# A change to a kernel

A Trainium2 kernel in raw Bass. Each change is traced through the code before it is run; then its result is given, and at the end why.

## The inputs

From the reference program:

~~~python
kernel_name = 'mk_pixart_seq_d1_seqx_r2_87c654'
~~~

The reference program's inputs, by name, type and shape:

~~~text
x: float32 [16, 224, 512]
cond_1024: float32 [16, 512]
ctx_1024: float32 [16, 750, 512]
L0_xcond_W_mod: float32 [512, 3072]
L0_xcond_b_mod: float32 [3072]
L0_xcond_W_qkv: float32 [512, 1536]
L0_xcond_b_qkv: float32 [1536]
L0_xcond_W_proj: float32 [512, 512]
L0_xcond_b_proj: float32 [512]
L0_xcond_W_qc: float32 [512, 512]
L0_xcond_b_qc: float32 [512]
L0_xcond_W_kvc: float32 [512, 1024]
L0_xcond_b_kvc: float32 [1024]
L0_xcond_W_cproj: float32 [512, 512]
L0_xcond_b_cproj: float32 [512]
L0_xcond_W_mlp1: float32 [512, 2048]
L0_xcond_b_mlp1: float32 [2048]
L0_xcond_W_mlp2: float32 [2048, 512]
L0_xcond_b_mlp2: float32 [512]
~~~

## The kernel

This version passes the check below. Parts that the changes do not touch are left out, as marked.

~~~python
from contextlib import ExitStack
import concourse.bass as bass
from concourse import mybir
ALU = mybir.AluOpType
ACT = mybir.ActivationFunctionType
F32 = mybir.dt.float32
F32R = mybir.dt.float32r
AX_X = mybir.AxisListType.X
P = 128
B, N, H = 16, 224, 512
S = 750
NH, HD = 16, 32
# ... lines 13 to 48 left out
def alloc(nc, ctx, phase):
    def sb(name, shape, dt=F32):
        return ctx.enter_context(nc.sbuf_tensor(f"{phase}_{name}", shape, dt))
    def ps(name, shape=(P, 512)):
        return ctx.enter_context(nc.psum_tensor(f"{phase}_{name}", list(shape), F32))
    sems = []
    def sem(name):
        sems.append(nc.alloc_semaphore(f"{phase}_{name}"))
        return sems[-1]
# ... lines 58 to 61 left out
    return sb, ps, sem
# ... lines 63 to 95 left out
        last = pool.memset(kst[j][TERMS * HD:TERMS * HD + 2].bitcast(F32), 1.0)
# ... lines 97 to 100 left out
def self_phase(nc, x, cond_t, w_mod, b_mod, w_qkv, b_qkv_t, w_proj, b_proj, w_qc, b_qc_t, gates, x1, qc, mod_t,
               context, w_kvc, b_kvc_t, wqkv, wqkv_raw, wkv, wkv_raw, c_in, seam, ident, neg_half, eps):
    with ExitStack() as ctx:
        sb, ps, sem = alloc(nc, ctx, "self")
# ... lines 105 to 127 left out
        psum = sb("psum", [QN, HPG + 1, N])
# ... lines 129 to 133 left out
        natq = [sb(f"natq_{s}", [P, KC, N], F32R) for s in "hl"]
# ... lines 135 to 141 left out
        seam.x_at, seam.kst_at, seam.qst_at, seam.qst_end = x_at, kst_at, qst_at, qst_end
        seam.free_at, seam.natq = prT_at, natq
        seam.room = Room(nc, "cross", prT_at, kst_at)
        seam.low = Room(nc, "cross", seam.spare_at, x_at)
        seam.kst = [room.take(f"kst{g}", [ROWS, HPG, S], F32R) for g, room in enumerate((seam.room, seam.low))]
        seam.qst = [seam.room.take(f"qst{g}", [ROWS, HPG, N], F32R) for g in range(2)]
        seam.nat_at = (qst_at - 4 * KC * S, qst_end - 4 * KC * S)
        seam.cT = [nc.alloc_sbuf_tensor_at(f"cross_cT_{s}", [P, KC, S], F32R, offset=at) for s, at in zip("hl", (x_at, kst_at))]
        seam.nat = [nc.alloc_sbuf_tensor_at(f"cross_nat_{s}", [P, KC, S], F32R, offset=at) for s, at in zip("hl", seam.nat_at)]
        seam.vt = nc.alloc_sbuf_tensor_at("cross_vt0", [SN, ST, H], F32, offset=qst_at)
        vt = sb("vt", [QN, 2, QT, H])
        ones = sb("ones", [QN, HD])
        ou = sb("ou", [P, N])
        nmax = sb("nmax", [QN, 2, HPG, QT])
# ... lines 156 to 161 stand in the diff
        ve1, ve2 = sb("ve1", [QN, QT]), sb("ve2", [QN, QT])
        rs1, rs2 = sb("rs1", [QN, QT]), sb("rs2", [QN, QT])
        nm1, nm2 = sb("nm1", [QN, QT]), sb("nm2", [QN, QT])
        st_c, mv_c = sb("st_c", [SN, ST, 6]), sb("mv_c", [SN, ST, 2])
        ve_c, rs_c, nm_c = sb("ve_c", [SN, ST]), sb("rs_c", [SN, ST]), sb("nm_c", [SN, ST])
        sc_ps = [ps(f"sc_ps{i}") for i in range(2)]
        st_ps = [ps(f"st_ps{i}") for i in range(2)]
        pj_ps = [ps(f"pj_ps{i}") for i in range(2)]
        tx_ps = ps("tx_ps")
        or_ps = ps("or_ps")
        R0 = 256
        x_loaded, res_loaded, gate_loaded = sem("x_loaded"), sem("res_loaded"), sem("gate_loaded")
        stats1, mvs1, vareps1, rstd1, nmr1, xhat1 = (sem(s) for s in ("stats1", "mvs1", "vareps1", "rstd1", "nmr1", "xhat1"))
        stats2, mvs2, vareps2, rstd2, nmr2, xhat2 = (sem(s) for s in ("stats2", "mvs2", "vareps2", "rstd2", "nmr2", "xhat2"))
        xT_ps, xT_v, xT_h, xT_l = sem("xT_ps"), sem("xT_v"), sem("xT_h"), sem("xT_l")
        k_ps, k_h, k_l = sem("k_ps"), sem("k_h"), sem("k_l")
        q_ps, q_h, q_l = sem("q_ps"), sem("q_h"), sem("q_l")
        c_ps, c_h, c_l = sem("c_ps"), sem("c_h"), sem("c_l")
        v_ps, v_done = sem("v_ps"), sem("v_done")
        k_stacked = [sem(f"k_stacked{p}") for p in range(2)]
        q_stacked = [sem(f"q_stacked{p}") for p in range(2)]
        first_q = [sem(f"first_q{j}") for j in range(HPG)]
        scored, maxed, m_h, m_ps, m_row, m_in = (sem(s) for s in ("scored", "maxed", "m_h", "m_ps", "m_row", "m_in"))
        turned, exped, p_summed, constant = (sem(s) for s in ("turned", "exped", "p_summed", "constant"))
# ... lines 186 to 205 left out
        MOD_BANK = (sc_ps[0], sc_ps[1], or_ps, pj_ps[1], pj_ps[0], pj_ps[1])
# ... lines 207 to 266 left out
        def tile_bank(o, t):
            return (st_ps + sc_ps)[t % 4] if o else pj_ps[t % 2]
# ... lines 269 to 272 left out
        def v_bank(t):
            return pj_ps[t % 2] if t in (2, 3) else sc_ps[t % 2]
# ... lines 275 to 289 left out
        def late(b, h, att, prv):
            if h >= LAG:
                return [(b, h - LAG)] if att else []
            return [(b.plus(-1), h - LAG + NH)] if prv else []
# ... lines 294 to 303 left out
        def _(sp):
# ... lines 305 to 331 left out
            def store_qc(b):
                sp.wait_ge(c_l, b.n(2, 2))
                for s in range(2):
                    sp.dma_start(qc[b.c, s].rearrange("(g p) n -> p g n", p=P), natq[s][:].bitcast(F32)).then_inc(qc_out, 16)
# ... lines 336 to 355 left out
            def body(b, att, nxt, prv, old):
# ... lines 357 to 382 left out
                if nxt:
                    stack(a, q_l, natq, qst, q_stacked, (0, 0, 1), early)
                if att:
                    place_maxima(b, 2)
                if nxt and b.c == 0:
                    stack(a, q_l, natq, qst, q_stacked, (0, 0, 1), range(2, HPG))
# ... lines 389 to 421 left out
            stack(Batch(0), q_l, natq, qst, q_stacked, (0, 0, 1))
# ... lines 423 to 425 left out
        def _(pe):
# ... lines 427 to 436 left out
            def channels(kind, o, c, m, w, first_chunk, src, done, halves=None):
                at = (first_chunk + m) * P
                for k in range(KC):
# ... lines 440 to 442 left out
                    last = product(pe, pj_ps[c][:, m * N:(m + 1) * N], (w[0][:, k, at:at + P], w[1][:, k, at:at + P]),
# ... lines 444 to 446 left out
            def tokens(kind, o, t, part, w, at, src, done):
                for k in range(2 * part, 2 * part + 2):
                    weights_ready(kind, t, part, o, k)
                    last = product(pe, pj_ps[t][0:QN, :], tuple(s[:, k, t * QN:(t + 1) * QN] for s in src),
# ... lines 451 to 588 left out
            def body(b, att, nxt, prv, old):
                for h in range(NH):
                    for o, l in late(b, h, att, prv):
# ... lines 592 to 622 left out
                    if b.c == 1 and h == 15:
                        pe.wait_ge(mlp_rows, 2)
                        turn_rows(pj_ps[1], lambda n, k: wm_mlp[0:B, n, 0, k * P:(k + 1) * P], mod_turned)
# ... lines 626 to 635 left out
            keep_warm(pe, pj_ps[0], ident, 16)
# ... lines 637 to 659 left out
        def _(dve):
# ... lines 661 to 673 left out
            def modulate(b, c):
# ... lines 675 to 678 left out
                for k in range(2):
                    m = 2 * c + k
                    last = dve.tensor_scalar(xv[:, m], bank[:, k * N:(k + 1) * N], mod_t[:, KC + m, b.c:b.c + 1],
                                             mod_t[:, m, b.c:b.c + 1], ALU.mult, ALU.add)
                last.then_inc(xT_v, 1)
            def lows(b, c, high, low, bias, first_chunk, dst):
                dve.wait_ge(high, b.n(2, c + 1))
                for m in range(2):
                    last = dve.scalar_tensor_tensor(out=dst[1][:, 2 * c + m], in0=pj_ps[c][:, m * N:(m + 1) * N],
                                                    scalar=bias[:, first_chunk + m:first_chunk + m + 1],
                                                    in1=dst[0][:, 2 * c + m].bitcast(F32), op0=ALU.add, op1=ALU.subtract)
                last.then_inc(low, 1)
            def add_bias(b, t):
# ... lines 692 to 695 left out
                dve.tensor_tensor(y[:, t], pj_ps[t][0:QN, :], bproj[:], ALU.add).then_inc(proj_done, 1)
            def low_o(b, g):
                dve.wait_ge(oT_h, b.n(KC, g + 1))
                dve.scalar_tensor_tensor(out=oT[1][:, g], in0=ou[:], scalar=bqkv[:, 2 * KC + g:2 * KC + g + 1],
                                         in1=oT[0][:, g].bitcast(F32), op0=ALU.add, op1=ALU.subtract).then_inc(oT_l, 1)
            def low_y(b, c):
                dve.wait_ge(yT_h, b.n(2, c + 1))
                dve.tensor_tensor(yT[1][:, 2 * c:2 * c + 2], tx_ps[:, 0:2 * N].rearrange("p (m n) -> p m n", m=2),
                                  yT[0][:, 2 * c:2 * c + 2].bitcast(F32), ALU.subtract).then_inc(yT_l, 1)
            def low_wkv(i):
                k, at = wkv_part(i)
                dve.wait_ge(wkv_h, i + 1)
                dve.tensor_tensor(wkv[1][:, k, at], wkv_raw[:, k, at], wkv[0][:, k, at].bitcast(F32), ALU.subtract).then_inc(wkv_l, 1)
# ... lines 709 to 720 left out
            def low_context(o, t):
# ... lines 722 to 725 left out
                dve.tensor_tensor(seam.cT[1][:, :, at], tile_bank(o, t)[:, 0:KC * SN].rearrange("p (k n) -> p k n", k=KC),
                                  seam.cT[0][:, :, at].bitcast(F32), ALU.subtract).then_inc(seam.cT_l, 1)
            def low_k(i):
                g, (c0, cn) = i // 2, KHALVES[i % 2]
                dve.wait_ge(seam.k_h, i + 1)
                dve.scalar_tensor_tensor(out=seam.nat[1][:, g, c0:c0 + cn], in0=k_bank(i)[:, 0:cn], scalar=seam.bkv[:, g:g + 1],
                                         in1=seam.nat[0][:, g, c0:c0 + cn].bitcast(F32), op0=ALU.add, op1=ALU.subtract).then_inc(seam.k_l, 1)
# ... lines 733 to 739 left out
            def split_maxima(b, g):
# ... lines 741 to 745 left out
                dve.tensor_tensor(mrow[1][:], turned, mrow[0][:].bitcast(F32), ALU.subtract).then_inc(m_row, 1)
# ... lines 747 to 753 left out
            def evict(kind, c, part, o):
                if kind == "k" and part == 1:
                    lows(o, c, k_h, k_l, bqkv, KC + 2 * c, nat)
                if kind == "q" and part == 1:
                    lows(o, c, q_h, q_l, bqs, 2 * c, natq)
                if kind == "c" and part == 1:
                    lows(o, c, c_h, c_l, bqcs, 2 * c, natq)
                if kind == "p" and part == 1:
                    add_bias(o, c)
            def body(b, att, nxt, prv, old):
                z, y2, far_b = b.plus(-1), b.plus(-2), b.plus(2)
                for h in range(NH):
                    if h % HPG == HPG - 1 and att:
                        split_maxima(b, h // HPG)
                    for f in fills(b, h, "kqcpv")[0:1]:
                        evict(*f)
# ... lines 770 to 773 left out
                    for f in fills(b, h, "kqcpv")[1:]:
                        evict(*f)
# ... lines 776 to 819 left out
            def low_w(i):
                raw, high, low, factor = CHUNKS[i]
                dve.wait_ge(w_h, i + 1)
                dve.scalar_tensor_tensor(out=low, in0=raw, scalar=factor, in1=high.bitcast(F32), op0=ALU.mult,
                                         op1=ALU.subtract).then_inc(w_l, 1)
            def first_rows(i, one):
                dve.wait_ge(mod_ps, i + 1)
                dve.scalar_tensor_tensor(out=vt[0:B, 0, i], in0=MOD_BANK[i][0:B, :], scalar=one, in1=bm[:, MOD[i] * H:(MOD[i] + 1) * H],
                                         op0=ALU.add, op1=ALU.add).then_inc(mod_rows, 1)
            def gate_rows(i):
                dve.wait_ge(mod_ps, i + 1)
                dve.wait_ge(bm_gates_in, 32)
                dve.tensor_tensor(wm_gates[0:B, i - 2, 0], MOD_BANK[i][0:B, :], bm_gates[i - 2][:], ALU.add).then_inc(rows_done, 1)
# ... lines 833 to 841 left out
            def keep_bias():
                dve.wait_ge(bm_turned, 1)
                dve.tensor_copy(bm_t[:, 0:KC], columns(st_ps[1])[:, 0:KC])
                dve.tensor_scalar(bm_t[:, KC:2 * KC], columns(st_ps[1])[:, KC:2 * KC], 1.0, None, ALU.add).then_inc(bm_kept, 1)
            def keep_modulation():
                dve.wait_ge(mod_turned, 2)
                dve.wait_ge(bm_kept, 1)
                dve.tensor_tensor(mod_t[:, 2 * KC:4 * KC], columns(pj_ps[1]), bm_t[:], ALU.add).then_inc(mod_done, 1)
            a = Batch(0)
            dve.wait_ge(exp_done, 1)
            dve.tensor_scalar(cond_d[:], cond_e[:], 1.0, None, ALU.add).then_inc(den_done, 1)
# ... lines 853 to 867 left out
            for c in range(2):
# ... lines 869 to 871 left out
                dve.tensor_tensor(xT[1][:, at], xv[:, at], xT[0][:, at].bitcast(F32), ALU.subtract).then_inc(xT_l, 1)
            dve.wait_ge(columns_in, 32)
            dve.tensor_scalar(bqs[:], bqkv[:, 0:KC], SCALE, None, ALU.mult)
            dve.tensor_scalar(bqcs[:], bqc[:], SCALE, None, ALU.mult).then_inc(bias_scaled, 1)
            dve.wait_ge(bias_scaled, 1)
            start = Batch(-1)
            for h in range(NH):
# ... lines 879 to 881 left out
                for f in fills(start, h, "kqcp"):
                    evict(*f)
# ... lines 884 to 888 left out
                    neg_mean(a.plus(1), mv1, rs1, nm1, rstd1, nmr1)
                if h in (7, 9):
                    modulate(a.plus(1), h // 2 - 3)
                if h == 8:
                    keep_bias()
            gate_rows(2)
            row_max(a, 0)
            bodies(body)
            last = Batch(B - 1)
            evict("c", 1, 1, last.plus(-1))
            low_y(last, 0)
            low_k(2 * KC - 1)
            low_y(last, 1)
            for t in range(ST - 1):
# ... lines 903 to 909 stand in the diff
                act.wait_ge(s_nmr, b.n(1, 1))
                act.activation(dst[:, t], src[:, t], ACT.Identity, bias=nm[:, t:t + 1], scale=rs[:, t:t + 1]).then_inc(s_out, 1)
            def high_wkv(i):
                k, at = wkv_part(i)
                act.wait_ge(wkv_in[i], 16)
                act.copy(wkv[0][:, k, at], wkv_raw[:, k, at]).then_inc(wkv_h, 1)
            def normalize_context(o, t):
                act.wait_ge(nmr_c, o + 1)
                act.activation(c_in[:, t], c_in[:, t], ACT.Identity, bias=nm_c[:, t:t + 1], scale=rs_c[:, t:t + 1]).then_inc(chat_c, 1)
            def high_context(o, t):
                act.wait_ge(seam.cT_ps, o * ST + t + 1)
                if o == 0 and t == 0:
                    act.wait_ge(v_ps, 2 * B)
                if o == 1 and t == 0:
# ... lines 924 to 937 left out
            def high_k(i):
# ... lines 939 to 943 left out
                act.activation(seam.nat[0][:, g, c0:c0 + cn], k_bank(i)[:, 0:cn], ACT.Identity, bias=seam.bkv[:, g:g + 1]).then_inc(seam.k_h, 1)
# ... lines 945 to 948 left out
            def highs(b, c, ready, high, bias, first_chunk, dst):
                act.wait_ge(ready, b.n(2, c + 1))
                for m in range(2):
                    last = act.activation(dst[0][:, 2 * c + m], pj_ps[c][:, m * N:(m + 1) * N], ACT.Identity,
                                          bias=bias[:, first_chunk + m:first_chunk + m + 1])
                last.then_inc(high, 1)
            def copy_v(b, t):
                act.wait_ge(v_ps, v_count(b, t))
                wait(act, pv_done, b.n(KC, -KC))
                act.copy(vt[:, b.par, t], pj_ps[t][0:QN, :]).then_inc(v_done, 1)
# ... lines 959 to 964 left out
            def high_o(b, g):
# ... lines 966 to 968 left out
                act.activation(oT[0][:, g], ou[:], ACT.Identity, bias=bqkv[:, 2 * KC + g:2 * KC + g + 1]).then_inc(oT_h, 1)
# ... lines 970 to 973 left out
            def evict(kind, c, part, o):
                if kind == "k" and part == 1:
                    if c == 0 and o.c == 0:
                        act.wait_ge(bias_scaled, 1)
                    if c == 0 and o.c > 0:
                        act.wait_ge(k_stacked[1 - o.par], o.plus(-1).pair(STACK, STACK))
                    highs(o, c, k_ps, k_h, bqkv, KC + 2 * c, nat)
                if kind == "q" and part == 1:
                    for j in range(HPG) if c == 0 and o.c == 1 else ():
                        act.wait_ge(first_q[j], 16 * TERMS)
                    if c == 0 and o.c > 1:
                        act.wait_ge(q_stacked[1 - o.par], q_count(o.plus(-1)))
                        wait(act, qc_out, o.n(32, -96))
                    highs(o, c, q_ps, q_h, bqs, 2 * c, natq)
                if kind == "c" and part == 1:
                    if c == 0:
                        near = min(o.c + 3, B - 1)
                        act.wait_ge(q_stacked[near % 2], q_count(Batch(near)))
                        wait(act, qc_out, o.n(32, 0))
                    highs(o, c, c_ps, c_h, bqcs, 2 * c, natq)
                if kind == "v" and part == 1:
                    copy_v(o, c)
            def body(b, att, nxt, prv, old):
                z, y2 = b.plus(-1), b.plus(-2)
                for h in range(NH):
                    for o, l in late(b, h, att, prv):
                        exps(o, l)
                    for f in fills(b, h, "kqvc"):
                        evict(*f)
# ... lines 1003 to 1036 left out
            def high_w(i):
                raw, high, _, factor = CHUNKS[i]
                act.wait_ge(w_in[i], 16)
                act.activation(high, raw, ACT.Identity, scale=factor).then_inc(w_h, 1)
# ... lines 1041 to 1052 left out
            for h in range(NH):
                for f in fills(start, h, "kqvc"):
                    evict(*f)
                if h in (3, 4):
                    apply_ln(a.plus(1), h - 3, x_in, x_in, rs1, nm1, nmr1, xhat1)
                if h in (13, 14):
                    high_x(a.plus(1), h - 13)
            bodies(body)
            last = Batch(B - 1)
            evict("c", 1, 1, last.plus(-1))
            highs_y(last, 0)
            high_k(2 * KC - 1)
            highs_y(last, 1)
            for t in range(ST - 1):
                high_context(1, t)
# ... lines 1068 to 1074 stand in the diff
                pool.wait_ge(s_mv, b.n(1, 1))
                pool.tensor_tensor(ve[:], mv[:, :, 1], eps[0:QN, 0:QT], ALU.add).then_inc(s_ve, 1)
                pool.wait_ge(s_ve, b.n(1, 1))
                pool.tensor_tensor(rs[:], ve[:], neg_half[0:QN, 0:QT], ALU.pow).then_inc(s_rstd, 1)
            def low_x(b, c):
                at = slice(2 * c, 2 * c + 2)
                pool.wait_ge(xT_h, b.n(2, c + 1))
                pool.tensor_tensor(xT[1][:, at], xv[:, at], xT[0][:, at].bitcast(F32), ALU.subtract).then_inc(xT_l, 1)
                pool.wait_ge(xT_l, b.n(2, c + 1))
            def sum_p(b, h):
                g, j = h // HPG, slot(h)
                pool.wait_ge(exped, b.n(NH, h + 1))
                wait(pool, sum_ps, b.n(KC, g if h % HPG else g - 1))
                wait(pool, p_summed, b.n(NH, h))
                pool.tensor_tensor(psum[:, j], prT[:, j, 0], prT[:, j, 1], ALU.add).then_inc(p_summed, 1)
            def residual(b, t):
# ... lines 1091 to 1093 left out
                pool.wait_ge(proj_done, b.n(2, t + 1))
                wait(pool, summed, b.n(2, t))
                pool.tensor_tensor(y[:, t], y[:, t], gate[:], ALU.mult).then_inc(gated, 1)
                pool.wait_ge(gated, b.n(2, t + 1))
                pool.tensor_tensor(y[:, t], y[:, t], x_res[:, t], ALU.add).then_inc(summed, 1)
            def inverse_std_context(o):
                pool.wait_ge(mvs_c, o + 1)
                wait(pool, chat_c, ST * o)
                pool.tensor_tensor(ve_c[:], mv_c[:, :, 1], eps[0:SN, 0:ST], ALU.add).then_inc(vareps_c, 1)
                pool.wait_ge(vareps_c, o + 1)
                pool.tensor_tensor(rs_c[:], ve_c[:], neg_half[0:SN, 0:ST], ALU.pow).then_inc(rstd_c, 1)
                pool.wait_ge(rstd_c, o + 1)
            def after_sums(b, h):
                wait(pool, p_summed, min(B * NH, b.n(NH, h + 1 - LAG)))
# ... lines 1108 to 1121 stand in the diff
                        low_x(far_b, 0)
                    if seam_step(b, h) in INVERSE_AT:
                        after_sums(b, h)
                        inverse_std_context(INVERSE_AT.index(seam_step(b, h)))
                    if h == 7 and far(b):
                        after_sums(b, h)
                        rstd(far_b, mv1, ve1, rs1, mvs1, vareps1, rstd1)
                        pool.wait_ge(rstd1, far_b.n(1, 1))
                    if b.c == B and h == 9:
                        pool.wait_ge(sum_ps, KC * B)
                        set_ones(pool, [seam.kst[0][:, j] for j in range(HPG)], seam.ones_set, 0)
                    if h in (12, 13) and prv:
                        after_sums(b, h)
                        residual(z, h - 12)
# ... lines 1136 to 1161 left out
BANKS = ("sc0", "sc1", "sc2", "even", "tr0", "tr1", "odd", "or")
# ... lines 1163 to 1167 left out
class First:
    def __init__(self, nc, sem, seam, low_at, wcp, mod_t, banks, pieces, x1, b_vc_t, b_cproj, b_mlp1_t):
# ... lines 1170 to 1190 left out
        self.turned = (banks[0], banks[1], banks[2], banks[6])
# ... lines 1192 to 1208 left out
def cross_phase(nc, ctx_in_dram, qc, o_dram, wkv, c_in, seam, pieces, ident, neg_half, eps, sems, banks, lead):
    sem = lambda name: sems(f"cross_{name}")
# ... lines 1211 to 1216 left out
    psum = seam.low.take("psum", [SN, HPG + 1, N])
# ... lines 1218 to 1236 left out
    lead.last = [prT[:, HPG], *(prT_last[:, j] for j in range(HPG - 1))]
    *sc_ps, even_ps, tr0_ps, tr1_ps, odd_ps, or_ps = banks
    tr_ps = (tr0_ps, tr1_ps)
    R0 = 256
    w_in = lead.w_in
    w_h, w_l, w1_l = lead.w_h, sem("w_l"), lead.w1_l
    c_loaded = [sem(f"c_loaded{t}") for t in range(ST)]
    stats_done, mvs, vareps, rstd, nmr, chat = (sem(s) for s in ("stats_done", "mvs", "vareps", "rstd", "nmr", "chat"))
    cT_ps, cT_h, cT_l = seam.cT_ps, seam.cT_h, seam.cT_l
    k_ps, k_h, k_l = seam.k_ps, seam.k_h, seam.k_l
    v_ps, v_done = seam.v_ps, seam.v_done
    k_stacked = seam.k_stacked + [sem(f"k_stacked{g}") for g in range(2, KC)]
    q_stacked = seam.q_stacked + [sem(f"q_stacked{g}") for g in range(2, KC)]
    k_last = sem("k_last")
# ... lines 1251 to 1256 stand in the diff
    UNITS = (((0, 0, SHALF[0], 0),), ((1, 0, SHALF[0], 0),), ((0, SHALF[0], SHALF[1], 0), (1, SHALF[0], SHALF[1], SHALF[1])))
    FILL = [[("k", 0, 0)], [("k", 0, 1)], [("k", 1, 0)], [("k", 1, 1)], [("k", 2, 0)], [("k", 2, 1)], [], [("v", 0)],
            [("k", 3, 0)], [("v", 1)], [("k", 3, 1), ("c", 0), ("c", 1)], [("v", 2), ("c", 2)], [("v", 3)], [("v", 4), ("c", 3)],
            [("c", 4)], [("v", 5), ("c", 5)]]
    PV_EARLY, TILE_EARLY = (6, 14), (("c", 0), ("c", 4))
    ORDER = [f for step in FILL for f in step]
    LAG = 6
    def last_step(b, h):
        return (b.c - (B - 1)) * NH + h
    CPROJ_AT = {11: 0, 12: 1, 13: 2, 14: 3}
    HIGH_O_AT, LOW_O_AT = {8: (2,), 9: (3,), 10: (0, 1)}, {8: (2,), 9: (3,), 10: (0, 1)}
    O_ORDER = (2, 3, 0, 1)
    HIGH_AT = {6: (0, 1), 7: (2, 3), 11: (4, 5), 12: (6, 7), 13: (8, 9), 14: (10, 11)}
# ... lines 1270 to 1317 left out
    def late(b, h, att, prv):
        if h >= LAG:
            return [(b, h - LAG)] if att else []
        return [(b.plus(-1), h - LAG + NH)] if prv else []
# ... lines 1322 to 1351 left out
    def sync(sp):
# ... lines 1353 to 1391 left out
        def body(b, att, nxt, prv):
            a = b.plus(1)
            for g in (2, 3, 0, 1):
# ... lines 1395 to 1401 left out
                    load_c(b.plus(3), t)
                if att:
                    place_maxima(b, (g + 2) % KC)
                if first(b) and g == 2:
                    stack_k(b, 3, range(2, HPG))
                if b.c == 1 and g == 1:
                    sp.dma_start(lead.bv[:], lead.b_vc_t).then_inc(lead.bv_in, 16)
                    sp.dma_start(lead.bcp[:], lead.b_cproj).then_inc(lead.bcp_in, 16)
                    sp.dma_start(lead.b1[:], lead.b_mlp1_t).then_inc(lead.b1_in, 16)
                if b.c == B - 1 and g == 3:
                    load_first_x()
                if b.c == B - 1:
                    load_pieces({2: range(0, 7), 3: range(7, 14), 0: range(14, len(pieces)), 1: ()}[g])
                for t in {0: (0, 1, 2), 1: (5,), 2: (), 3: ()}[g] if more(b) else ():
# ... lines 1416 to 1421 stand in the diff
        stack_k(Batch(0), 2)
        load_q(Batch(0), 3)
        sp.wait_ge(seam.qc_out, 32 * B)
        stack_k(Batch(0), 3, range(2))
        bodies(sp, body)
    def tensor(pe):
        def fill_(body_b, fill, halves=(0, 1)):
            kind, *where = fill
            b = body_b.plus(OF[kind])
            if 0 in halves:
                wait(pe, *bank_free(body_b, fill))
                wait(pe, m_row, body_b.n(KC, turns_before(fill)))
            if kind == "c":
                t, = where
# ... lines 1436 to 1465 left out
            if j == 0 and u == 0:
                pe.wait_ge(k_stacked[g], b.n(STACK, STACK // 2 if b.c == B - 1 and g == 3 else STACK))
            if j == 2 and u == 0 and b.c == B - 1 and g == 3:
                pe.wait_ge(k_last, STACK // 2)
                pe.wait_ge(q_stacked[g], b.n(QSTACK, QSTACK))
            wait(pe, maxed, b.n(NH * 3, h * 3 + u - 2))
            for t, c0, cn, at in UNITS[u]:
                last = pe.matmul(sc_ps[u][0:QN, at:at + cn], qst[g][0:TERMS * HD, j, t * QN:(t + 1) * QN],
                                 kst[g][j][0:TERMS * HD, c0:c0 + cn], start=True, stop=True)
            last.then_inc(scored[u], 1)
        def score_t(b, h, c):
            g, j = h // HPG, h % HPG
            if b.c == 0 and j == 0 and c == 0:
# ... lines 1479 to 1484 stand in the diff
                last = pe.matmul(bank(h, c)[0:SN, m * N:(m + 1) * N], kst[g][j][:, kt * SN:(kt + 1) * SN],
                                 qst[g][:, j, :], start=True, stop=True)
            last.then_inc(st_ps, 1)
        def pv(b, g):
            pe.wait_ge(exped, b.n(3 * NH, 3 * HPG * (g + 1)))
            if g == 0:
                pe.wait_ge(v_done, b.n(ST, ST))
            wait(pe, o_done, b.n(KC, g))
            for kt in range(ST):
                for j in range(HPG):
                    h = g * HPG + j
                    last = pe.matmul(or_ps[HD * j:HD * j + HD, 0:N], vt[b.par][:, kt, h * HD:h * HD + HD],
                                     prT[:, slot(h), kt], start=kt == 0, stop=kt == ST - 1)
# ... lines 1498 to 1548 left out
        def body(b, att, nxt, prv):
            a = b.plus(1)
            for h in range(NH):
                step = last_step(b, h)
                cproj_due, steady = CPROJ_AT.get(step), step < 0
                for o, l in late(b, h, att, prv):
# ... lines 1555 to 1563 left out
                for o, l in late(b, h, att, prv):
# ... lines 1565 to 1577 left out
                for o, l in late(b, h, att, prv):
# ... lines 1579 to 1602 left out
    def vector(dve):
# ... lines 1604 to 1620 left out
        def low(b, fill):
            kind, *where = fill
            at_b, b = b, b.plus(OF[kind])
            if kind == "c":
# ... lines 1625 to 1627 left out
                dve.tensor_tensor(cT[1][:, :, at], place(at_b, fill)[:, 0:KC * SN].rearrange("p (k n) -> p k n", k=KC),
                                  cT[0][:, :, at].bitcast(F32), ALU.subtract).then_inc(cT_l, 1)
            if kind == "k":
# ... lines 1631 to 1633 left out
                dve.scalar_tensor_tensor(out=nat[1][:, g, c0:c0 + cn], in0=place(at_b, fill)[:, 0:cn], scalar=bkv[:, g:g + 1],
                                         in1=nat[0][:, g, c0:c0 + cn].bitcast(F32), op0=ALU.add, op1=ALU.subtract).then_inc(k_l, 1)
# ... lines 1636 to 1643 left out
        def first_low_o(g):
            dve.wait_ge(lead.oT_h, O_ORDER.index(g) + 1)
            dve.scalar_tensor_tensor(out=lead.oT[1][:, g], in0=lead.o_raw[:, g], scalar=lead.bv[:, g:g + 1],
                                     in1=lead.oT[0][:, g].bitcast(F32), op0=ALU.add, op1=ALU.subtract).then_inc(lead.oT_l, 1)
        def first_residual(t):
            dve.wait_ge(lead.cp_ps, t + 1)
            dve.wait_ge(lead.x_biased, t + 1)
            dve.tensor_tensor(lead.x2[:, t], (even_ps, odd_ps)[t % 2][:], lead.x2[:, t], ALU.add).then_inc(lead.x2_done, 1)
# ... lines 1652 to 1660 left out
        def first_modulate(t):
            dve.wait_ge(lead.xT_ps, t + 1)
            for k in range(KC):
                for r0, r1, b in segments(t):
                    last = dve.tensor_scalar(lead.xv[k][:, t * P + r0:t * P + r1], lead.turned[t][:, k * P + r0:k * P + r1],
                                             lead.mod_t[:, KC + k, b:b + 1], lead.mod_t[:, k, b:b + 1], ALU.mult, ALU.add)
            last.then_inc(lead.xv_done, 1)
        def first_low_x():
            for k in range(KC):
                dve.wait_ge(lead.xT_h, k + 1)
                dve.tensor_tensor(lead.xT[1][:, k], lead.xv[k], lead.xT[0][:, k].bitcast(F32), ALU.subtract).then_inc(lead.xT_l, 1)
# ... lines 1672 to 1675 left out
        def split_maxima(b, g):
# ... lines 1677 to 1681 left out
            dve.tensor_tensor(mrow[1][:], turned, mrow[0][:].bitcast(F32), ALU.subtract).then_inc(m_row, 1)
# ... lines 1683 to 1717 left out
                    invert(o, g)
                for g in LOW_O_AT.get(step, ()):
                    first_low_o(g)
                if step in MODULATE_AT:
                    first_modulate(MODULATE_AT[step])
                if step == SPLIT_X_AT:
                    first_low_x()
                if far(b) and h in STATS_AT:
                    stats(b.plus(2), STATS_AT.index(h))
                if far(b) and h in (4, 9):
                    aggregate(b.plus(2), h // 6)
                if far(b) and h in (6, 10):
                    neg_mean(b.plus(2), h // 10)
# ... lines 1731 to 1736 stand in the diff
            if t % 3 == 0:
                act.wait_ge(nmr, here(b).n(2, t // 3 + 1))
            act.activation(c_in[:, t], c_in[:, t], ACT.Identity, bias=nm[:, t:t + 1], scale=rs[:, t:t + 1]).then_inc(chat, 1)
        def high(b, fill):
            kind, *where = fill
            at_b, b = b, b.plus(OF[kind])
            if kind == "c":
                t, = where
                act.wait_ge(cT_ps, b.n(ST, t + 1))
                wait(act, v_ps, b.n(ST, t + 1 - ST))
                wait(act, k_ps, b.n(2 * KC, 0 if t >= 4 else -1))
                act.copy(cT[0][:, :, t * SN:(t + 1) * SN], place(at_b, fill)[:, 0:KC * SN].rearrange("p (k n) -> p k n", k=KC)).then_inc(cT_h, 1)
            if kind == "k":
# ... lines 1750 to 1754 left out
                act.activation(nat[0][:, g, c0:c0 + cn], place(at_b, fill)[:, 0:cn], ACT.Identity, bias=bkv[:, g:g + 1]).then_inc(k_h, 1)
# ... lines 1756 to 1763 left out
        def first_high_o(g):
# ... lines 1765 to 1771 left out
            act.activation(lead.oT[0][:, g], lead.o_raw[:, g], ACT.Identity, bias=lead.bv[:, g:g + 1]).then_inc(lead.oT_h, 1)
        def first_ln(t):
            act.wait_ge(lead.nmr, t + 1)
            act.activation(lead.x2[:, GT + t], lead.x2[:, t], ACT.Identity, bias=lead.nm[:, t:t + 1],
# ... lines 1776 to 1795 left out
        def body(b, att, nxt, prv):
            for h in range(NH):
                for c in range(ST // 2):
# ... lines 1799 to 1802 left out
                    for o, l in late(b, h, att, prv):
                        exps(o, l, c)
                for f, o in fill_at(b, h, "kv") if h + 1 in PV_EARLY else ():
                    high(o, f)
                for f, o in fill_at(b, h, "c") if h not in PV_EARLY else ():
                    high(o, f)
                step = last_step(b, h)
                for i in HIGH_AT.get(step, ()):
                    high_piece(i)
                for g in HIGH_O_AT.get(step, ()):
                    first_high_o(g)
                if step in NORM_AT:
                    first_ln(NORM_AT[step])
                if step == SPLIT_X_AT:
                    first_high_x()
# ... lines 1818 to 1823 stand in the diff
            at = slice(3 * half, 3 * half + 3)
            pool.wait_ge(mvs, here(b).n(2, half + 1))
            pool.tensor_tensor(ve[:, at], mv[:, at, 1], eps[0:SN, 0:3], ALU.add).then_inc(vareps, 1)
            pool.wait_ge(vareps, here(b).n(2, half + 1))
            pool.tensor_tensor(rs[:, at], ve[:, at], neg_half[0:SN, 0:3], ALU.pow).then_inc(rstd, 1)
        def low_piece(i):
            pool.wait_ge(w_h, i + 1)
            pool.tensor_tensor(pieces[i][3], pieces[i][1], pieces[i][2].bitcast(F32), ALU.subtract).then_inc(w_l if i < KC else w1_l, 1)
        def first_bias_x(t):
            if t == 0:
                pool.wait_ge(lead.bcp_in, 16)
            pool.wait_ge(lead.first_x[t], 16)
            pool.tensor_tensor(lead.x2[:, t], lead.x2[:, t], lead.bcp[:], ALU.add).then_inc(lead.x_biased, 1)
        def first_inverse_std(t):
            pool.wait_ge(lead.mvs, t + 1)
            pool.tensor_tensor(lead.ve[:, t:t + 1], lead.mv[:, t, 1:2], eps[:, 0:1], ALU.add).then_inc(lead.vareps, 1)
# ... lines 1840 to 1851 left out
        def sum_p(b, h):
            g, j = h // HPG, slot(h)
            pool.wait_ge(exped, b.n(3 * NH, 3 * h + 3))
            wait(pool, sum_ps, b.n(KC, g if h % HPG else g - 1))
            wait(pool, p_summed, b.n(NH, h))
            pool.tensor_tensor(part[:], prT[:, j, 0:2], prT[:, j, 2:4], ALU.add).then_inc(pre_summed, 1)
            pool.wait_ge(pre_summed, b.n(2 * NH, 2 * h + 1))
            pool.tensor_tensor(part[:], part[:], prT[:, j, 4:6], ALU.add).then_inc(pre_summed, 1)
            pool.wait_ge(pre_summed, b.n(2 * NH, 2 * h + 2))
            pool.tensor_tensor(psum[:, j], part[:, 0], part[:, 1], ALU.add).then_inc(p_summed, 1)
        def body(b, att, nxt, prv):
            for h in range(NH):
                for o, g in late_group(b, h - 3, att, prv):
                    store(o, g)
                for o, l in late(b, h, att, prv):
                    if not whole(o, l):
                        sum_p(o, l)
# ... lines 1869 to 1884 left out
def mlp_phase(nc, x1, o_dram, pieces, w1, b_mlp1_t, w_mlp2, b_mlp2, seam, low_at, gates, out, ident, neg_half, eps, sems, banks, lead):
# ... lines 1886 to 1889 left out
    sem = lambda name: sems(f"mlp_{name}")
# ... lines 1891 to 1909 left out
    h_ps, a_ps, (c_ps, t_ps) = banks[:2], banks[2:6], banks[6:]
# ... lines 1911 to 2075 left out
    def vector(dve):
        def low_w2(m):
            dve.wait_ge(w2_h, m + 1)
            dve.tensor_tensor(w2[1][:, m], w2_raw[:, m], w2[0][:, m].bitcast(F32), ALU.subtract).then_inc(w2_l, 1)
# ... lines 2080 to 2091 left out
        def low_o(u):
            dve.wait_ge(oT_h, u + 1)
            for g in range(KC):
                last = dve.scalar_tensor_tensor(out=oT[1][:, g], in0=o_in[:, g], scalar=bv[:, g:g + 1],
                                                in1=oT[0][:, g].bitcast(F32), op0=ALU.add, op1=ALU.subtract)
            last.then_inc(oT_l, 1)
        def residual(u):
# ... lines 2099 to 2102 left out
            dve.tensor_tensor(tile(n, t), c_ps[:], x_in[:], ALU.add).then_inc(x2_done, 1)
            statistics(u)
            neg_mean(u)
        def modulate(u):
# ... lines 2107 to 2109 left out
            for k in range(KC):
                for r0, r1, b in segments(u):
                    last = dve.tensor_scalar(xv[:, k, t * P + r0:t * P + r1], t_ps[:, k * P + r0:k * P + r1],
                                             mod_t[:, KC + k, b:b + 1], mod_t[:, k, b:b + 1], ALU.mult, ALU.add)
            last.then_inc(xv_done, 1)
        def low_x(n):
            for k in range(KC):
                dve.wait_ge(xT_h, KC * n + k + 1)
                dve.tensor_tensor(xT[1][:, k], xv[:, k], xT[0][:, k].bitcast(F32), ALU.subtract).then_inc(xT_l, 1)
        def split_h(q):
# ... lines 2120 to 2126 left out
            dve.tensor_tensor(hT[1][:, q % GR], hv[:], hT[0][:, q % GR].bitcast(F32), ALU.subtract).then_inc(h_l, 1)
# ... lines 2128 to 2133 left out
        def add_bias(n):
            if n == 0:
                dve.wait_ge(b2_in, 16)
            for t in range(GT):
                dve.wait_ge(a_done, GT * n + t + 1)
                wait(dve, out_done, 16 * GT * n)
                dve.tensor_tensor(y(t), a_ps[t][:], b2[:], ALU.add).then_inc(y_done, 1)
        def last_result(t):
# ... lines 2142 to 2147 left out
            dve.tensor_tensor(y(t), y(t), tile(n, t), ALU.add).then_inc(last_summed, 1)
# ... lines 2149 to 2169 left out
    def scalar(act):
# ... lines 2171 to 2178 left out
        def high_o(u):
            act.wait_ge(o_loaded, 16 * (u + 1 - GT))
            wait(act, cp_ps, u)
            for g in range(KC):
                last = act.activation(oT[0][:, g], o_in[:, g], ACT.Identity, bias=bv[:, g:g + 1])
            last.then_inc(oT_h, 1)
        def apply_ln(u):
            n, t = u // GT, u % GT
            act.wait_ge(nmr, u + 1)
            act.activation(x_in[:], tile(n, t), ACT.Identity, bias=nm[:, t:t + 1], scale=rs[:, t:t + 1]).then_inc(xhat, 1)
# ... lines 2189 to 2194 left out
        def gelu(q):
# ... lines 2196 to 2198 left out
            act.activation(hv[:], h_ps[q % 2][:], ACT.Gelu_apprx_tanh, bias=b1[:, c:c + 1]).then_inc(h_act, 1)
# ... lines 2200 to 2215 left out
    def gpsimd(pool):
        def low_piece(i):
            pool.wait_ge(w_h, i + 1)
            pool.tensor_tensor(pieces[i][3], pieces[i][1], pieces[i][2].bitcast(F32), ALU.subtract).then_inc(w1_l, 1)
        def bias_x(u):
            pool.wait_ge(x_loaded, 16 * (u + 1 - GT))
            pool.tensor_tensor(x_in[:], x_in[:], bcp[:], ALU.add).then_inc(x_biased, 1)
        def inverse_std(u):
# ... lines 2224 to 2226 left out
            pool.tensor_tensor(ve[:, t:t + 1], mv[:, t, 1:2], eps[:, 0:1], ALU.add).then_inc(vareps, 1)
            pool.wait_ge(vareps, u + 1)
            pool.tensor_tensor(rs[:, t:t + 1], ve[:, t:t + 1], neg_half[:, 0:1], ALU.pow).then_inc(rstd, 1)
        def finish(n):
            for t in range(GT):
# ... lines 2232 to 2236 left out
                pool.tensor_tensor(y(t), y(t), tile(n, t), ALU.add).then_inc(summed, 1)
        def prepare_last(t):
# ... lines 2239 to 2243 left out
            pool.tensor_tensor(tile(n, t), tile(n, t), y(t), ALU.add).then_inc(x_prepared, 1)
# ... lines 2245 to 2254 left out
        pool.wait_ge(b2_in, 16)
        for t in range(GT):
            prepare_last(t)
    return sync, tensor, vector, scalar, gpsimd
def build(nc, x, context, cond_t, w_mod, b_mod, w_qkv, b_qkv_t, w_proj, b_proj, w_qc, b_qc_t, w_kvc, b_kvc_t,
          w_cproj, b_cproj, w_mlp1, b_mlp1_t, w_mlp2, b_mlp2, out):
    x1 = nc.dram_tensor("x1", (B, N, H), F32, kind="Internal").ap()
    qc = nc.dram_tensor("qc", (B, 2, H, N), F32, kind="Internal").ap()
    o_cross = nc.dram_tensor("o_cross", (H, B, N), F32, kind="Internal").ap()
    gates = nc.dram_tensor("gates", (2, B, H), F32, kind="Internal").ap()
    with ExitStack() as ctx:
        sb, ps, sem = alloc(nc, ctx, "shared")
        ident = sb("ident", [P, P])
        neg_half, eps = sb("neg_half", [P, 8]), sb("eps", [P, 8])
        mod_t = sb("mod_t", [P, 4 * KC, B])
        seam = Seam(sem, sb("bkv", [P, 2 * KC]))
        def place(name, size):
            at = nc.sbuf_base
            ctx.enter_context(nc.sbuf_tensor(name, [P, size], F32))
            return at
        def view(name, shape, dtype, at, words):
            return nc.alloc_sbuf_tensor_at(name, shape, dtype, offset=at + 4 * words)
        a = place("place_a", 2 * KC * 3 * H)
        wqkv = [view(f"self_wqkv_{s}", [P, KC, 3 * H], F32R, a, i * KC * 3 * H) for i, s in enumerate("hl")]
        wqkv_raw = view("self_wqkv_raw", [P, KC, 3 * H], F32, a, KC * 3 * H)
        wkv = [view(f"cross_wkv_{s}", [P, KC, 2 * H], F32R, a, i * KC * 2 * H) for i, s in enumerate("hl")]
        wkv_raw = view("cross_wkv_raw", [P, KC, 2 * H], F32, a, KC * 2 * H)
        c_in = view("cross_c_in", [SN, ST, H], F32, a, 2 * KC * 2 * H)
        wcp = [view(f"mlp_wcp_{s}", [P, KC, H], F32R, a, i * KC * H) for i, s in enumerate("hl")]
        wcp_raw = view("mlp_wcp_raw", [P, KC, H], F32, a, KC * H)
        w1_high = view("mlp_w1_h", [P, KC, MLP], F32R, a, 2 * KC * H)
        seam.spare_at = a + 4 * (2 * KC * 2 * H + ST * H)
        self_phase(nc, x, cond_t, w_mod, b_mod, w_qkv, b_qkv_t, w_proj, b_proj, w_qc, b_qc_t, gates, x1, qc, mod_t,
                   context, w_kvc, b_kvc_t, wqkv, wqkv_raw, wkv, wkv_raw, c_in, seam, ident, neg_half, eps)
        low_at = nc.sbuf_base
        places = (seam.x_at, seam.kst_at, *seam.nat_at)
        w1_raw = [view(f"mlp_w1_raw{k}", [P, MLP], F32, at, 0) for k, at in enumerate(places)]
        w1 = (w1_high, [view(f"mlp_w1_l{k}", [P, MLP], F32R, at, 0) for k, at in enumerate(places)])
        pieces = [(w_cproj[k * P:(k + 1) * P], wcp_raw[:, k], wcp[0][:, k], wcp[1][:, k]) for k in range(KC)]
        for j in range(MLP // H):
            at = slice(j * H, (j + 1) * H)
            pieces += [(w_mlp1[k * P:(k + 1) * P, at], w1_raw[k][:, at], w1[0][:, k, at], w1[1][k][:, at]) for k in range(KC)]
        with ExitStack() as late:
            _, ps, sems = alloc(nc, late, "late")
            banks = [ps(f"{name}_ps") for name in BANKS]
            lead = First(nc, sems, seam, low_at, wcp, mod_t[:, 2 * KC:4 * KC], banks, len(pieces), x1, b_kvc_t[:, KC:2 * KC], b_cproj, b_mlp1_t)
            cross = cross_phase(nc, context, qc, o_cross, wkv, c_in, seam, pieces, ident, neg_half, eps, sems, banks, lead)
            mlp = mlp_phase(nc, x1, o_cross, pieces, w1, b_mlp1_t, w_mlp2, b_mlp2, seam, low_at, gates, out, ident, neg_half, eps,
                            sems, banks, lead)
            block = late.enter_context(nc.Block())
            block.sync(both(cross[0], mlp[0]))
            block.tensor(both(cross[1], mlp[1]))
            block.vector(both(cross[2], mlp[2]))
            block.scalar(both(cross[3], mlp[3]))
            block.gpsimd(both(cross[4], mlp[4]))
def kernel(x, cond_1024, ctx_1024, **weights):
    import numpy as np
    import concourse.bacc as bacc
    from concourse.bass_utils import run_bass_kernel_spmd
    w = {name.replace("L0_xcond_", ""): np.asarray(a) for name, a in weights.items()}
    def columns(v):
# ... lines 2316 to 2330 left out
~~~

## The check

Each version is built for the chip and then run in the instruction-level simulator with its race detector on. The run must end, and the outputs must be finite and agree with the reference within bounds. A version can fail by a data race, a semaphore race, a deadlock, NaN or inf, wrong values, a read of memory that it has not written, or a refusal by the build. The simulator fills memory that was never written with NaN and refuses most reads of bytes that still belong to an earlier tile.

## Change 1, to the kernel above

~~~diff
--- before.py
+++ after.py
@@ -156,6 +156,7 @@
         mrow = [sb(f"mrow_{s}", [HPG * QT, QN], F32R) for s in "hl"]
         rb = sb("rb", [P, N])
         bqs, bqcs = sb("bqs", [P, KC]), sb("bqcs", [P, KC])
+        seam.bqcs = bqcs
         st1, st2 = sb("st1", [QN, QT, 6]), sb("st2", [QN, QT, 6])
         turn = sb("turn", [1, 1])
         mv1, mv2 = sb("mv1", [QN, QT, 2]), sb("mv2", [QN, QT, 2])
@@ -903,7 +904,6 @@
                 low_context(1, t)
             evict("c", 0, 1, last)
             low_context(1, ST - 1)
-            evict("c", 1, 1, last)
         @block.scalar
         def _(act):
             def apply_ln(b, t, src, dst, rs, nm, s_nmr, s_out):
@@ -1068,7 +1068,6 @@
             evict("c", 0, 1, last)
             high_context(1, ST - 1)
             load_context(2)
-            evict("c", 1, 1, last)
         @block.gpsimd
         def _(pool):
             def rstd(b, mv, ve, rs, s_mv, s_ve, s_rstd):
@@ -1108,14 +1107,17 @@
             def body(b, att, nxt, prv, old):
                 a, z, y2, far_b = b.plus(1), b.plus(-1), b.plus(-2), b.plus(2)
                 for h in range(NH):
+                    if h == 0 and b.c == B - 1:
+                        for o, l in late(b, h, att, prv):
+                            sum_p(o, l)
                     if h == 0 and old:
-                        after_sums(b, -1)
+                        after_sums(b, h if b.c == B - 1 else -1)
                         rstd(y2, mv2, ve2, rs2, mvs2, vareps2, rstd2)
                         pool.wait_ge(rstd2, y2.n(1, 1))
                     if h == 15 and far(b):
                         after_sums(b, 14)
                         low_x(far_b, 1)
-                    for o, l in late(b, h, att, prv):
+                    for o, l in late(b, h, att, prv) if h > 0 or b.c != B - 1 else ():
                         sum_p(o, l)
                     if h == 14 and far(b):
                         after_sums(b, h)
@@ -1251,6 +1253,7 @@
     scored = [sem(f"scored{u}") for u in range(3)]
     maxed, m_least, m_ps, m_h, m_row, m_in = (sem(s) for s in ("maxed", "m_least", "m_ps", "m_h", "m_row", "m_in"))
     st_ps, exped, pre_summed, p_summed, constant = (sem(s) for s in ("st_ps", "exped", "pre_summed", "p_summed", "constant"))
+    rest_h, rest_l = sem("rest_h"), sem("rest_l")
     pv_done, inverted = lead.pv_done, lead.inverted
     sum_ps, o_done, o_out = lead.sum_ps, lead.o_done, lead.o_out
     STACK, QSTACK = 16 * HPG * TERMS, 16 * TERMS
@@ -1416,6 +1419,7 @@
                     load_c(b.plus(3), t)
         def first(b):
             return isinstance(b.i, int) and b.c == 0
+        sp.wait_ge(rest_l, 1)
         for s in range(2):
             sp.dma_start(qc[B - 1, s].rearrange("(g p) n -> p g n", p=P), seam.natq[s][:].bitcast(F32)).then_inc(seam.qc_out, 16)
         load_q(Batch(0), 2)
@@ -1479,6 +1483,8 @@
                 pe.wait_ge(seam.ones_set, g + 1)
             if j == 0 and c == 0:
                 pe.wait_ge(m_in, b.n(32 * KC, 32 * (g + 1)))
+            if b.c == 0 and h == 0 and c == 0:
+                pe.wait_ge(rest_l, 1)
             wait(pe, exped, b.n(3 * NH, 3 * h + c - 1))
             for m in range(2):
                 kt = 2 * c + m
@@ -1731,6 +1737,11 @@
         dve.memset(ones[:], 1.0).then_inc(constant, 1)
         for u in range(3):
             row_max(Batch(0), 0, u)
+        dve.wait_ge(rest_h, 1)
+        for m in range(2):
+            last = dve.scalar_tensor_tensor(out=seam.natq[1][:, 2 + m], in0=tr1_ps[:, m * N:(m + 1) * N], scalar=seam.bqcs[:, 2 + m:3 + m],
+                                            in1=seam.natq[0][:, 2 + m].bitcast(F32), op0=ALU.add, op1=ALU.subtract)
+        last.then_inc(rest_l, 1)
         bodies(dve, body)
     def scalar(act):
         def apply_ln(b, t):
@@ -1818,6 +1829,9 @@
                     act.activation(lead.gelu_first[:], eps[0:1, 0:1], ACT.Gelu_apprx_tanh)
                 if far(b) and 8 <= h < 8 + ST:
                     apply_ln(b.plus(2), h - 8)
+        for m in range(2):
+            last = act.activation(seam.natq[0][:, 2 + m], tr1_ps[:, m * N:(m + 1) * N], ACT.Identity, bias=seam.bqcs[:, 2 + m:3 + m])
+        last.then_inc(rest_h, 1)
         bodies(act, body)
     def gpsimd(pool):
         def inverse_std(b, half):
~~~

### Trace

1. Inventory, in diff order.
- `seam.bqcs = bqcs` publishes the self-phase [P, KC] tile.
- `evict("c", 1, 1, last)` leaves the self vector queue, and the same call leaves the self scalar queue. These wrote `natq` chunks 2 and 3 from `pj_ps[1]` and raised `c_l` and `c_h`.
- Self Pool body: at `b.c == B - 1`, h = 0, `sum_p` moves ahead of `rstd(y2, ...)`, with `after_sums(b, 0)` there.
- Two new semaphores, `rest_h` and `rest_l`.
- Cross sync waits `rest_l` before storing `qc[B - 1]`.
- Cross tensor waits `rest_l` in `score_t` at batch 0, h 0, c 0.
- Cross vector does the low half out of `tr1_ps`, after three `row_max`.
- Cross scalar does the high half before `bodies`.

2. Is `tr1_ps` the bank that the last c product filled? The self allocations run sc0, sc1, st0, st1, pj0, pj1, tx, or: `pj_ps[1]` is the sixth. `BANKS` is sc0, sc1, sc2, even, tr0, tr1, odd, or: tr1 is also the sixth. Both lists take eight 2 KiB banks from the same allocator, the first released at the end of the self `ExitStack`. Eight banks are all of PSUM, so with allocation in order the address is the same. Nothing printed allocates PSUM in between.

3. Do the values match? `lows` and `highs` with c = 1 use `dst[..][:, 2 * c + m]`, meaning chunks 2 and 3, columns `m * N:(m + 1) * N`, and bias `first_chunk + m` with `first_chunk = 2 * c = 2`. The new lines use `2 + m`, `bqcs[:, 2 + m:3 + m]` and the same columns. m = 0 gives bias column 2 and PSUM 0:224; m = 1 gives column 3 and 224:448. The arithmetic is identical.

4. Operand rules: the ScalarE read is fp32 from PSUM with a [128,1] pointer bias. The VectorE instruction has one tensor input in PSUM and one in SBUF, which respects the limit of one PSUM tensor input in the Trainium skill's PSUM page. All operands start at partition 0 and the outputs are SBUF. Legal.

5. Waits that left with the removed calls. `highs` waited `c_ps` at `b.n(2, 2)`, which is 32 for the last batch. The new scalar code waits on nothing. It sits in the next block, so the order between the PE matmul and this read rests on the end of the self block. The `cross[...]` queues run in a separate `nc.Block()` after `self_phase` returned. The previous code crossed the same edge with other data: `natq` written in self by ScalarE and VectorE was read by the cross SP store. The printed lines do not show the barrier. Queue order cannot supply this edge, so it is the block boundary or nothing. The removed c = 1 call carried no overwrite guard; the `q_stacked` and `qc_out` waits are under `if c == 0`, and `evict("c", 0, 1, last)` remains in the self scalar queue.

6. Does anything still wait for the missing increments? `c_l` now ends at 31 and `c_h` at 31. `store_qc(b)` waits `c_l` at `b.n(2, 2)`; for b = 15 that would be 32. The store of batch 15 is in the cross sync queue (`qc[B - 1, s]`), and `sp.wait_ge(seam.qc_out, 32 * B)` counts 15 stores of 32 plus those 32, 512 in all, so `store_qc(15)` is not issued in self. Other waits on `c_l` would be PE guarding reuse of `pj_ps[0]` and `pj_ps[1]`, in lines left out; the last c product has nothing printed after it on `pj_ps[1]`, since `tile_bank(1, t)` uses st and sc banks.

7. `natq` order in cross. ScalarE writes `natq[0]` chunks 2 and 3, then `last.then_inc(rest_h, 1)` rides the second activation. ScalarE is strict FIFO with completion increments, so both have landed. DVE waits `rest_h` 1, reads `natq[0]`, writes `natq[1]`, and raises `rest_l` on its second instruction. SP waits `rest_l` 1 before either store, and through that chain both halves are ordered. Then `load_q(Batch(0), 2)` follows; it reads `qc[0]`, stored long before.

8. Can SP's new wait close a cycle? SP waits for DVE; DVE first runs `row_max(Batch(0), 0, u)` for u = 0, 1, 2, which need `scored[u]`. PE's score for head 0 needs `k_stacked[0]` and q group 0. Groups 0 and 1 are `seam.kst`, `seam.qst`, `seam.k_stacked`, `seam.q_stacked`, prepared in the seam; what stands behind the new wait is `load_q` 2, 3 and `stack_k` 2, 3. Head 0 needs neither. For u = 0, 1, 2, `wait(pe, maxed, ... u - 2)` asks at most 0. ScalarE's part waits for nothing, so `rest_h` comes. The chain ends.

9. Does PE overwrite `tr1_ps` too early? The guard is `if b.c == 0 and h == 0 and c == 0: pe.wait_ge(rest_l, 1)`. With LAG = 6, `score_t(0, 0, 0)` is issued at body step 6. Just before the guard PE waits `m_in` 32, which needs DVE's `split_maxima(0, 0)` in the body, queued behind the rest instructions; so every score_t write follows the read. Steps 0 to 5 issue scores, which go to `sc_ps[u]`, and fills k(0,0) to k(2,1), plus the maxima transpose. Their banks come from `place` and a line not printed. If the bank of k(0,0) or k(0,1) were tr1, PE would race the reads. The definitions are left out; this stays open as the main PSUM doubt.

10. Who owns the `bqcs` bytes in cross? The tile was allocated in self after `vt`, above the recorded `qst_end`. The printed cross tensors go to `a`..`spare_at`, `prT_at`..`kst_at`, `spare_at`..`x_at`, `x_at`, `kst_at`, `qst_at` and the `nat_at` pair, which ends at `qst_end`. All these addresses were recorded before `vt` was allocated, so none of the printed ranges reaches `bqcs`, provided the rooms respect their ends. Lines 1211 to 1236 hold further cross tensors, with `ones` and maxima tiles written by DVE before it reads `bqcs`; their addresses are left out. The writer is clear: `dve.tensor_scalar(bqcs[:], bqc[:], SCALE, ...)` in self, under that name.

11. Pool reorder. At b = 15, h = 0, `late` gives (14, 16 - LAG). `sum_p` raises `p_summed` to 14·16 + 16 - LAG + 1 = 241 - LAG. `after_sums(b, 0)` waits `b.n(NH, 1 - LAG)` = 240 + 1 - LAG, the same number, already issued. Can the delayed `rstd(13)` starve the exp it now waits for? ScalarE's body issues `exps(o, l)` first at each h, and `evict` follows. Those exps depend on batch 14's maxima and PE, earlier than batch 13's normalisation consumers in step order. A DVE wait on `rstd2` at step 0 could only delay later DVE work, not head 16 - LAG of batch 14. The later loop is skipped only by `h > 0 or b.c != B - 1`, so no head is summed twice or lost. At h = 1 the loop resumes with 17 - LAG. At b = 14 and b = 16 the old order and `after_sums(b, -1)` stand.

12. Semaphore counts: `rest_h` and `rest_l` each get one increment and are waited at 1 only; no other increment can meet those waits.

13. Weighing. No printed line breaks order, values or liveness. The riskiest new access is the read of `tr1_ps` across the block boundary. Its overwrite by score_t is closed by `pe.wait_ge(rest_l, 1)`, while early fills and the tail placement of `bqcs` stay unseen. If it fails, a race on tr1 or on the bqcs bytes would be met first. The forecast is a pass.

Verdict before the run: it passes the check (chance of passing: 68 in 100).

### Result

The version read memory that it had not written, or went out of bounds.

~~~text
RuntimeError: Attempt to read data for psum tensor late_tr1_ps (id: 14) accessed memory that's potentially conflicting with
  - self_pj_ps1 (line 53, 
~~~

## Trying a fix

The message says that a read through `late_tr1_ps` (id 14) met bytes that still belong to `self_pj_ps1`; `line 53` stands in the entry of `self_pj_ps1`, and the text is cut after it. Step 2 matched the addresses, and this confirms an overlap, but not ownership. The last c product was written through the self handle `pj_ps[1]`. Before `bodies`, change 1 reads it through `tr1_ps`, through which nothing printed has yet written. Both the `act.activation` and the `dve.scalar_tensor_tensor` line do so. The repair has to read through the handle that wrote. Publishing it on `seam`, as `natq` and `bqcs` are, keeps the moved work in the cross block; copying the product out in self would add back an instruction there. No other added line reads by a new name.

~~~diff
--- before.py
+++ after.py
@@ -169,4 +169,5 @@
         st_ps = [ps(f"st_ps{i}") for i in range(2)]
         pj_ps = [ps(f"pj_ps{i}") for i in range(2)]
+        seam.rest_ps = pj_ps[1]
         tx_ps = ps("tx_ps")
         or_ps = ps("or_ps")
@@ -1740,5 +1741,5 @@
         dve.wait_ge(rest_h, 1)
         for m in range(2):
-            last = dve.scalar_tensor_tensor(out=seam.natq[1][:, 2 + m], in0=tr1_ps[:, m * N:(m + 1) * N], scalar=seam.bqcs[:, 2 + m:3 + m],
+            last = dve.scalar_tensor_tensor(out=seam.natq[1][:, 2 + m], in0=seam.rest_ps[:, m * N:(m + 1) * N], scalar=seam.bqcs[:, 2 + m:3 + m],
                                             in1=seam.natq[0][:, 2 + m].bitcast(F32), op0=ALU.add, op1=ALU.subtract)
         last.then_inc(rest_l, 1)
@@ -1831,5 +1832,5 @@
                     apply_ln(b.plus(2), h - 8)
         for m in range(2):
-            last = act.activation(seam.natq[0][:, 2 + m], tr1_ps[:, m * N:(m + 1) * N], ACT.Identity, bias=seam.bqcs[:, 2 + m:3 + m])
+            last = act.activation(seam.natq[0][:, 2 + m], seam.rest_ps[:, m * N:(m + 1) * N], ACT.Identity, bias=seam.bqcs[:, 2 + m:3 + m])
         last.then_inc(rest_h, 1)
         bodies(act, body)
~~~

Both reads now name the tensor through which PE wrote the product, so ownership and address agree; `natq` is already read after its release in the same way. No count, space or order changes. The refusal may have hidden a second fault: an early fill on the tr1 bank before `rest_l`, or a cross tile over the bytes of `bqcs`. Those placements are not printed, so a pass is likely but not sure. Chance of passing: 72 in 100.

The patched version passed the check.

The run confirms that the refusal hung on the handle alone: with `seam.rest_ps` in both reads the check passes, and the race detector reports nothing on the early fills or the bytes of `bqcs`. The reads keep their address, order and waits, so the patch quiets an ownership check while the engines do the same as before; it was not run on a chip. Nothing of the change is given up.

## Why change 1 failed

The deciding rule is the check's own, stated under "The check": it refuses a read of bytes that still belong to an earlier tile. Before the change, the removed `evict("c", 1, 1, last)` calls read the product in the self phase, through the handle that PE had written.

A chip has no tensor names, and the Trainium skill's PSUM page says that PSUM data are not reset within a process. The same bank would still hold the sums, so only the checker objects, provided the boundary between the phases orders PE before the read. That boundary's code is not printed.

The trace in hindsight. Step 2 found that "the address is the same" and closed on it, as if equal addresses made a legal read. Asking who writes the late name before its first read gives no one in the printed lines. Step 10 asked that question for `bqcs`, where the handle is the same. Step 5's comparison with `natq` missed the difference: `seam.natq` carries the original handle across, while `tr1_ps` does not.

Step 13 ranked a race on tr1 or on the `bqcs` bytes first; neither showed in the patched version, which keeps those placements. Step 10's list of placements also omitted those based on `low_at = nc.sbuf_base`. Step 11 stated without a printed line that a DVE wait on `rstd2` could only delay later DVE work; the patched version keeps the reorder and passes. The counts in steps 6, 8 and 11 hold on recount.

To carry over. When a change moves the reading of a result into a phase that allocates the same memory again, check that the reader uses the tensor handle through which the result was written; an equal address does not satisfy this checker.
